# A change to a kernel

A Trainium2 kernel in raw Bass. Each change is traced through the code before it is run; then its result is given, and at the end why.

## The inputs

From the reference program:

~~~python
kernel_name = 'mk_prb_d2_jaxref_r8_04f8fb'
~~~

The reference program's inputs, by name, type and shape:

~~~text
L0_attn_hidden_states: float32 [8, 256, 128]
L0_attn_Wq: float32 [128, 128]
L0_attn_bq: float32 [128]
L0_attn_Wk: float32 [128, 128]
L0_attn_bk: float32 [128]
L0_attn_Wv: float32 [128, 128]
L0_attn_bv: float32 [128]
L0_ffn_router_w: float32 [128, 8]
L0_ffn_router_b: float32 [8]
L0_ffn_w1: float32 [8, 128, 1024]
L0_ffn_b1: float32 [8, 1024]
L0_ffn_w2: float32 [8, 512, 128]
L0_ffn_b2: float32 [8, 128]
L1_attn_Wq: float32 [128, 128]
L1_attn_Wk: float32 [128, 128]
L1_attn_Wv: float32 [128, 128]
L1_attn_Wo: float32 [128, 128]
L1_attn_lambda_q1: float32 [4]
L1_attn_lambda_k1: float32 [4]
L1_attn_lambda_q2: float32 [4]
L1_attn_lambda_k2: float32 [4]
L1_attn_subln_w: float32 [8]
L1_ffn_w_router: float32 [128, 8]
L1_ffn_wi: float32 [8, 128, 512]
L1_ffn_wo: float32 [8, 512, 128]
~~~

## The kernel

This version passes the check below. Parts that the changes do not touch are left out, as marked.

~~~python
import numpy as np
import concourse.bass as bass
from concourse import mybir
from contextlib import ExitStack
F32 = mybir.dt.float32
BF16 = mybir.dt.bfloat16
I32 = mybir.dt.int32
ALU = mybir.AluOpType
ACT = mybir.ActivationFunctionType
AX = mybir.AxisListType
P = 128
NB, SEQ, D = 8, 256, 128
NT = NB * SEQ // P
TPB = SEQ // P
H = 16
HD0 = D // H
HD1 = HD0 // 2
WINDOW = 32
NX = P + WINDOW
E, FF = 8, 512
FC = FF // P
CAP = 64
MT = NT + E - 1
EPS = 1e-5
LAMBDA_INIT = float(0.8 - 0.6 * np.exp(-0.3 * 12))
TERMS = 6
QPART = (0, 0, 0, 1, 1, 2)
KPART = (0, 1, 2, 0, 1, 0)
TERM_RUNS = ((0, 3), (3, 2), (5, 1))
BIG = 1e30
E0_PACE = 0.7
F0 = 2
F1 = 1
E1_PACE = 0.5
GATHER_DELAY = 8
S1 = 1
E0_DELAY = 20
VW = HD0 + 1
VROW = H * VW + 32 - VW
GELU_C = float(np.sqrt(2.0 / np.pi))
GELU_A = 0.044715
class Mark:
    def __init__(self, sem, value):
        self.sem, self.value = sem, value
class Queue:
    def __init__(self, sem):
        self.sem, self.count, self.steps, self.passed = sem, 0, [], {}
    def wait(self, *marks):
        for m in marks:
            if m is None:
                continue
            key = id(m.sem)
            if self.passed.get(key, 0) < m.value:
                self.passed[key] = m.value
                self.steps.append(lambda e, m=m: e.wait_ge(m.sem, m.value))
    def do(self, step):
        self.steps.append(step)
    def mark(self, step):
        self.count += 1
        self.steps.append(lambda e: step(e).then_inc(self.sem, 1))
        return Mark(self.sem, self.count)
    def dma(self, group, step):
        group.n += 16
        self.steps.append(lambda e: step(e).then_inc(group.sem, 16))
    def play(self, engine):
        for step in self.steps:
            step(engine)
class DmaGroup:
    def __init__(self, sem):
        self.sem, self.n = sem, 0
    def done(self):
        return Mark(self.sem, self.n)
class Buffer:
    def __init__(self, ap):
        self.ap, self.free = ap, []
def constants_f32():
    parts = [np.eye(P), np.tile(np.arange(CAP), (P, 1)), np.tile(np.arange(E, 0, -1), (P, 1)),
             np.tile(np.arange(NT) * P, (P, 1)),
             np.tile((np.arange(E)[None, :] <= np.arange(E)[:, None]).ravel(), (P, 1)),
             np.tile(np.arange(MT), (P, 1))]
    return np.concatenate(parts, axis=1).astype(np.float32)
def constants_masks():
    p = np.arange(P)[:, None]
    c = np.arange(NX)[None, :]
    mask = [np.where(np.abs(c - p) <= WINDOW, 0.0, -BIG), np.where(np.abs(c - WINDOW - p) <= WINDOW, 0.0, -BIG)]
    parts = [np.eye(P), (p < np.arange(P)[None, :]), np.ones((P, P))] + mask
    return np.concatenate(parts, axis=1).astype(np.float32)
def build(nc, d):
    ctx = ExitStack()
    with ctx:
        def sb(name, shape, dt=F32):
            return ctx.enter_context(nc.sbuf_tensor(name, shape, dt))
        def sem(name):
            return ctx.enter_context(nc.semaphore(name))
        groups = []
        def group(name):
            groups.append(DmaGroup(sem(name)))
            return groups[-1]
# ... lines 99 to 101 left out
        at = 0
# ... lines 103 to 107 left out
        identb, before, onesb, maskb = cb[:, 0:P], cb[:, P:2 * P], cb[:, 2 * P:3 * P], cb[:, 3 * P:]
# ... lines 109 to 122 left out
        XE = regA[:, 0:4096].rearrange("p (g e c) -> p g e c", e=E, g=NB)
        G = regA[:, 4096:8192].rearrange("p (b f n) -> p b f n", b=2, f=FC)
# ... lines 125 to 133 left out
        xsT = [Buffer(regB[:, 5120 + P * i:5120 + P * (i + 1)]) for i in range(2)]
        tg = [Buffer(regB[:, 5376 + 512 * i:5376 + 512 * (i + 1)]) for i in range(1)]
        ga = [Buffer(regB[:, 5888:6400])]
        gaT = [Buffer(regB[:, 6400:6912])]
        ysb = [Buffer(regB[:, 6912 + P * i:6912 + P * (i + 1)]) for i in range(2)]
        ygat = regB[:, 4608:4608 + NT * P].rearrange("p (t c) -> p t c", c=D)
        bias3 = sb("bias3", [P, 3, 72], BF16)
        biasf = regB[:, 7992:7992 + 144].rearrange("p (k n) -> p k n", k=2)
        Qst = [sb(f"Qst{i}", [P, H, SEQ], BF16)[:, :, :] for i in range(2)]
        Kst = [sb(f"Kst{i}", [P, H, SEQ], BF16)[:, :, :] for i in range(2)]
        Qst.append(xnT[:, :].bitcast(BF16).rearrange("p (h n) -> p h n", h=H))
        Kst.append(xn_tok[:, :, :].bitcast(BF16).rearrange("p t c -> p (t c)").rearrange("p (h n) -> p h n", h=H))
        late_tok = attn_tok[:, 6:16, :].rearrange("p t c -> p (t c)")
        q32s = [Buffer(sb("q32", [P, 512])[:, :]), Buffer(late_tok[:, 0:512])]
        partss = [Buffer(sb("parts", [P, 3, 512], BF16)[:, :, :]),
                  Buffer(late_tok[:, 512:1280].bitcast(BF16).rearrange("p (k n) -> p k n", k=3))]
        V = sb("V", [P, NT, VROW])
        PT = [Buffer(sb(f"PT{i}", [P, 1024])) for i in range(5)]
        OT = [Buffer(sb(f"OT{i}", [P, 512])) for i in range(2)]
        Otok = [Buffer(sb(f"Otok{i}", [P, 2 * TPB, H, VW])) for i in range(2)]
        rec = sb("rec", [P, 2 * TPB * H])
        osc = sb("osc", [P, 2 * TPB * H * HD0])
        sq = sb("sq", [P, TPB * H * HD0])
        ms = sb("ms", [P, TPB * H])
        mbuf = [sb(f"mbuf{i}", [P, TPB, 2 * H]) for i in range(2)]
        M2 = [sb(f"M2{i}", [P, TPB, 2, 2 * H], BF16) for i in range(2)]
        MTs = [Buffer(sb(f"MTs{i}", [64, SEQ], BF16)) for i in range(2)]
        mfree = [[], []]
        stats = sb("stats", [P, NT, 6])
        mv = sb("mv", [P, NT, 2])
# ... lines 164 to 170 left out
        ohf = [sb(f"ohf{k}", [P, NT, E]) for k in range(2)]
        ohb = [sb(f"ohb{k}", [P, NT + 1, E], BF16) for k in range(2)]
        rank = sb("rank", [P, 2 * NT, E])
        cnt = regB[:, 7680:7808].rearrange("p (e t) -> p e t", e=E)
        tiles_of = sb("tiles_of", [P, 2, E])
        posf = sb("posf", [P, NT])
        posi = sb("posi", [P, NT], I32)
        endsc = regB[:, 7808:7808 + MT * E].rearrange("p (t e) -> p t e", e=E)
        tef = sb("tef", [P, MT])
        tei = sb("tei", [P, MT], I32)
        posm = sb("posm", [P, NT, E])
        PS = ctx.enter_context(nc.psum_tensor("PS", [P, 8, 512], F32))
        bankA, bankB = Buffer(PS[:, 0:2, :]), Buffer(PS[:, 2:4, :])
        bankV, bankM, bank6, bank7 = (Buffer(PS[:, i, :]) for i in (4, 5, 6, 7))
        bank_for_ln = [bank7, bankV, bank7, bankV]
        ln_done = {}
        Q6 = [nc.dram_tensor(f"Q6_{L}", (NB // 2, TERMS, D, 2, SEQ), BF16, kind="Internal").ap() for L in range(2)]
        K6 = [nc.dram_tensor(f"K6_{L}", (NB // 2, TERMS, D, 2, SEQ), BF16, kind="Internal").ap() for L in range(2)]
        Mx = [nc.dram_tensor(f"Mx_{L}", (NB, 2, (1, 2)[L] * H, SEQ), BF16, kind="Internal").ap() for L in range(2)]
        B3 = nc.dram_tensor("B3", (3, P, 72), BF16, kind="Internal").ap()
        Xs = nc.dram_tensor("Xs", (MT * P, D), F32, kind="Internal").ap()
        Ys = nc.dram_tensor("Ys", (MT * P, D), F32, kind="Internal").ap()
        g_c, g_w, g_e0, g_e1 = (group(n) for n in ("ld_const", "ld_small", "ld_exp0", "ld_exp1"))
        w_e1 = Mark(g_e1.sem, 32)
        xin = d["x"].rearrange("b (t p) c -> p (b t) c", p=P)
# ... lines 196 to 200 left out
        sp.dma(g_c, lambda e: e.dma_start(cf[:, :], d["cf"]))
        sp.dma(g_c, lambda e: e.dma_start(PT[0].ap[:, 0:3 * P + 2 * NX], d["cb"]))
        for dst, name in ((wsmall[:, :, :], "wsmall"), (wr[:, :, :], "wr"), (rb[:, :], "rb"), (bqk[:, :], "bqk"),
                          (bvb[:, :], "bvb"), (lamv[:, :, :], "lamv"), (subln[:, :], "subln"),
                          (biasf[:, 0, :], "bias")):
            sp.dma(g_w, lambda e, dst=dst, name=name: e.dma_start(dst, d[name]))
        w1_d = d["w1"].rearrange("e p n -> p e n")
        w2_d = d["w2"].rearrange("e (c p) n -> p e c n", p=P)
        loaded, small = g_c.done(), g_w.done()
        pool.do(lambda e: e.memset(lam[:, :], 0.0))
        m_zero = pool.mark(lambda e: e.memset(attn_tok[:, 0:6, :], 0.0))
        m_set = []
# ... lines 213 to 225 left out
        act.wait(loaded)
        consts = act.mark(lambda e: e.copy(cb[:, :], PT[0].ap[:, 0:3 * P + 2 * NX]))
        PT[0].free = [consts]
        for e_ in range(0, E, 2):
            sp.dma(g_e0, lambda e, e_=e_: e.dma_start(w1[:, e_:e_ + 2, :], w1_d[:, e_:e_ + 2, :]))
# ... lines 231 to 269 left out
        def side_by_side(*tasks):
            live = list(tasks)
            while live:
                for t in list(live):
                    if next(t, "end") == "end":
                        live.remove(t)
                yield
        def layer_norm(c, ready, dst_tok, dstT):
            lo, hi = 4 * c, 4 * c + 4
            dve.wait(*ready)
            for i in range(lo, hi):
                a = dve.mark(lambda e, i=i: e.bn_stats(stats[:, i, :], x_tok[:, i, :]))
# ... lines 282 to 294 left out
            bank = bank_for_ln[c % len(bank_for_ln)]
            pe.wait(tok, consts, *bank.free)
            for i in range(4):
                a = pe.mark(lambda e, i=i: e.transpose(bank.ap[:, P * i:P * (i + 1)], dst_tok[:, lo + i, :], ident))
# ... lines 299 to 302 left out
            yield
        def pick_first_max(src, out_f, out_b, ready):
            def bc(t):
                return t.unsqueeze(2).to_broadcast([P, NT, E])
            dve.wait(ready)
            a = dve.mark(lambda e: e.tensor_reduce(mx[:, :], src, AX.X, ALU.max))
            dve.wait(a)
# ... lines 310 to 322 left out
            return a
        def logits(L, c, xT, bank):
            pe.wait(small, ln_done[c][1], *(bank.free if c == 0 else []))
            for i in range(4 * c, 4 * c + 4):
                a = pe.mark(lambda e, i=i: e.matmul(bank.ap[:, E * i:E * (i + 1)], xT[:, P * i:P * (i + 1)],
                                                    wr[:, L, :], start=True, stop=True))
            return a
        def route0():
# ... lines 331 to 336 left out
            bank6.free = [a]
            dve.wait(consts)
            a = yield from pick_first_max(lg[:, :, :], ohf[0][:, :, :], ohb[0][:, 0:NT, :], a)
            yield
# ... lines 341 to 387 left out
        def experts0(te_m, scattered):
            pe.wait(te_m, w_e0, late["bias"], consts)
            loads, reg = {}, {}
            def load(j):
                if j < MT:
                    g = group(f"ld_xs{j}") if j < 4 else loads[j - 4]
                    sp.wait(scattered, *xs[j % 4].free)
                    sp.dma(g, lambda e: e.dma_start(xs[j % 4].ap, Xs[P * j:P * (j + 1), :]))
                    loads[j] = g
                    loads[j, "done"] = g.done()
            def turn(j):
                t = xsT[j % 2]
                pe.wait(loads[j, "done"], *bankM.free)
                a = pe.mark(lambda e: e.transpose(bankM.ap[:, 0:P], xs[j % 4].ap, ident))
                xs[j % 4].free = [a]
                load(j + 4)
                act.wait(a, *t.free)
                bankM.free = [act.mark(lambda e: e.copy(t.ap, bankM.ap[:, 0:P]))]
                reg[j, "xT"] = bankM.free[0]
# ... lines 407 to 423 left out
            def hidden(j):
                t = xsT[j % 2]
                def expert_of(e):
                    reg[j] = e.value_load(tei[0:1, j:j + 1], min_val=0, max_val=E - 1)
                pe.do(expert_of)
                pe.wait(reg[j, "xT"])
                for half, bank in ((1, bank7), (0, bank6)):
                    pe.wait(*bank.free)
                    pe.do(lambda e, half=half, bank=bank: e.matmul(
                        bank.ap, t.ap, w1[:, bass.ds(reg[j], 1), FF * half:FF * (half + 1)], start=True, stop=False))
# ... lines 434 to 446 left out
            def turn_hidden(j):
                pe.wait(reg[j, "g"], *bank7.free)
                for c in range(FC):
                    a = pe.mark(lambda e, c=c: e.transpose(bank7.ap[:, P * c:P * (c + 1)],
                                                           ga[0].ap[:, P * c:P * (c + 1)], ident))
                ga[0].free = [a]
                dve.wait(a, *gaT[0].free)
                gt = dve.mark(lambda e: e.tensor_copy(gaT[0].ap, bank7.ap))
                bank7.free = [gt]
                reg[j, "gT"] = gt
# ... lines 457 to 480 left out
            for c in range(4):
                rows = slice(4 * c, 4 * c + 4)
                dve.wait(st0["gathered", c], *(x_ready.get(i) for i in range(4 * c, 4 * c + 4)))
                a = dve.mark(lambda e, rows=rows: e.tensor_tensor(x_tok[:, rows, :], x_tok[:, rows, :],
                                                                  ygat[:, rows, :], ALU.add))
# ... lines 486 to 494 left out
        x_ready = {}
        def project(L, c, xT, st):
            hd = (HD0, HD1)[L]
            landed = [group(f"terms{L}_{c}_{n}") for n in "qk"]
            def split(which):
# ... lines 500 to 525 left out
                for t, n in TERM_RUNS:
                    src = parts.ap[:, QPART[t]:QPART[t] + 1, :].to_broadcast([P, n, 512]) if which == 0 else (
                        parts.ap[:, 0:n, :])
                    sp.dma(g, lambda e, t=t, n=n, dst=dst, src=src: e.dma_start(
                        dst[c, t:t + n, :, :, :].rearrange("t f b n -> f t (b n)"), src))
                parts.free = [g.done()]
                yield
            yield from side_by_side(split(0), split(1))
            pe.wait(*bankM.free)
            for i in range(4):
                a = pe.mark(lambda e, i=i: e.matmul(bankM.ap[:, P * i:P * (i + 1)],
                                                    xT[:, 512 * c + P * i:512 * c + P * (i + 1)],
                                                    wsmall[:, 3 * L + 2, :], start=True, stop=True))
            st["x_read", c] = a
            vo = V[:, 4 * c:4 * c + 4, 0:H * VW].rearrange("p t (h v) -> p t h v", v=VW)
            dve.wait(a, *(V_read.get(b) for b in (2 * c, 2 * c + 1)))
            for i in range(4):
                vi = bankM.ap[:, P * i:P * (i + 1)].rearrange("p (h v) -> p h v", v=HD0)
                if L == 0:
                    a = dve.mark(lambda e, i=i, vi=vi: e.tensor_tensor(
                        vo[:, i, :, 0:HD0], vi, bvb[:, :].rearrange("p (h v) -> p h v", v=HD0), ALU.add))
                else:
                    a = dve.mark(lambda e, i=i, vi=vi: e.tensor_copy(vo[:, i, :, 0:HD0], vi))
            bankM.free = [a]
            st["V", c] = a
            st["terms", c] = [g.done() for g in landed]
            yield
        V_read = {}
        stack_ready = [None, None, None]
        count = {"pt": 0, "ot": 0, "o": 0, "m": 0}
        def attention(L, st):
            halves = (1, 2)[L]
            rows = TERMS * (HD0, HD1)[L]
            kA = (66, 50)[L]
            kB = kA + 2
            hpu = (2, 1)[L]
            units = H // hpu
            ups = 4 // hpu
            lead = units + (4, 6)[L]
            hh = halves * H
            bankT = (bankM, bankV)[L]
            bankTb = bankT.ap.bitcast(BF16)
            due = {}
            made = []
            groups_of = {}
            def after(slot, step):
                due.setdefault(slot, []).append(step)
            def load_stack(b):
                i = (b + 2 * L) % 3
                key = "stack", i
                g = groups_of.get(key) or group(f"stack{L}_{i}")
                groups_of[key] = g
                sp.wait(*st["terms", b // 2], *stack_ready[i])
                for src, dst in ((Q6[L], Qst[i]), (K6[L], Kst[i])):
                    for r in range(halves):
                        v = src[b // 2, :, :, b % 2, :].rearrange("t (d r h) n -> (t d) r h n", r=halves, h=H)[:, r, :, :]
                        sp.dma(g, lambda e, r=r, dst=dst, v=v: e.dma_start(dst[64 * r:64 * r + rows, :, :], v))
                st["stack", b] = g.done()
            def first(n):
                b, u = divmod(n, units)
                i, Q, K = b % 2, Qst[(b + 2 * L) % 3], Kst[(b + 2 * L) % 3]
                mo = mbuf[i][:, :, 0:hh].rearrange("p q (r h) -> p r q h", r=halves)
                pe.wait(st["stack", b], consts, *bankA.free)
                if L == 0:
                    for s in range(hpu):
                        h = hpu * u + s
                        pe.do(lambda e, s=s: e.matmul(bankA.ap[:, s, 0:2 * NX], identb, maskb, start=True,
                                                      stop=False, skip_group_check=True))
                        for q in range(TPB):
                            k0 = q * (SEQ - NX)
                            a = pe.mark(lambda e, s=s, h=h, q=q, k0=k0: e.matmul(
                                bankA.ap[:, s, NX * q:NX * (q + 1)], Q[0:kA, h, P * q:P * (q + 1)],
                                K[0:kA, h, k0:k0 + NX], start=False, stop=q == 1, skip_group_check=True))
                    src = bankA.ap[:, :, 0:2 * NX].rearrange("p s (q n) -> p s q n", q=2)
                    dst = mbuf[i][:, :, 2 * u:2 * u + 2].rearrange("p q s -> p s q")
                else:
                    for q in range(TPB):
                        for r in range(2):
                            a = pe.mark(lambda e, r=r, q=q: e.matmul(
                                bankA.ap[:, r, SEQ * q:SEQ * (q + 1)], Q[64 * r:64 * r + kA, u, P * q:P * (q + 1)],
                                K[64 * r:64 * r + kA, u, :], start=True, stop=True))
                    src = bankA.ap.rearrange("p r (q n) -> p r q n", q=2)
                    dst = mo[:, :, :, u]
                dve.wait(a, *mfree[i])
                a = dve.mark(lambda e: e.tensor_reduce(dst, src, AX.X, ALU.max))
                bankA.free = [a]
                return a
            def split_max(b, ready):
                i = b % 2
                dve.wait(ready)
                a = dve.mark(lambda e: e.tensor_copy(M2[i][:, :, 0, 0:hh], mbuf[i][:, :, 0:hh]))
                dve.wait(a)
                a = dve.mark(lambda e: e.tensor_tensor(M2[i][:, :, 1, 0:hh], mbuf[i][:, :, 0:hh],
                                                       M2[i][:, :, 0, 0:hh], ALU.subtract))
                mfree[i] = [a]
                return a
            def place_max(b, ready):
                i, t = b % 2, MTs[b % 2]
                pe.wait(ready, *bankT.free)
                for k in range(2):
                    for q in range(TPB):
                        a = pe.mark(lambda e, k=k, q=q: e.transpose(
                            bankTb[32 * k:32 * k + hh, P * q:P * (q + 1)], M2[i][:, q, k, 0:hh], identb))
                dve.wait(a, *t.free)
                for k in range(2):
                    a = dve.mark(lambda e, k=k: e.tensor_copy(t.ap[32 * k:32 * k + hh, :],
                                                              bankTb[32 * k:32 * k + hh, 0:SEQ]))
                bankT.free = [a]
                key = "max", i
                g = groups_of.get(key) or group(f"max{L}_{i}")
                groups_of[key] = g
                sp.wait(a)
                for k in range(2):
                    sp.dma(g, lambda e, k=k: e.dma_start(Mx[L][b, k, :, :], t.ap[32 * k:32 * k + hh, :]))
                sp.wait(g.done())
                Q = Qst[(b + 2 * L) % 3]
                for r in range(halves):
                    sp.dma(g, lambda e, r=r: e.dma_start(Q[64 * r + kA:64 * r + kA + 2, :, :],
                                                         Mx[L][b, :, H * r:H * (r + 1), :]))
                t.free = [g.done()]
                st["max", b] = g.done()
            def second(n):
                b, u = divmod(n, units)
                Q, K = Qst[(b + 2 * L) % 3], Kst[(b + 2 * L) % 3]
                pt = PT[count["pt"] % len(PT)]
                count["pt"] += 1
                pe.wait(st["max", b], *bankB.free)
                if L == 0:
                    for s in range(hpu):
                        h = hpu * u + s
                        pe.do(lambda e, s=s: e.matmul(bankB.ap[:, s, 0:2 * NX], identb, maskb, start=True,
                                                      stop=False, skip_group_check=True))
                        for k in range(TPB):
                            q0 = k * (SEQ - NX)
                            a = pe.mark(lambda e, s=s, h=h, k=k, q0=q0: e.matmul(
                                bankB.ap[:, s, NX * k:NX * (k + 1)], K[0:kB, h, P * k:P * (k + 1)],
                                Q[0:kB, h, q0:q0 + NX], start=False, stop=k == 1, skip_group_check=True))
                    src, w = bankB.ap[:, :, 0:2 * NX], 4 * NX
                else:
                    for k in range(TPB):
                        for r in range(2):
                            a = pe.mark(lambda e, r=r, k=k: e.matmul(
                                bankB.ap[:, r, SEQ * k:SEQ * (k + 1)], K[64 * r:64 * r + kB, u, P * k:P * (k + 1)],
                                Q[64 * r:64 * r + kB, u, :], start=True, stop=True))
                    src, w = bankB.ap, 2 * 512
                if u == units - 1:
                    stack_ready[(b + 2 * L) % 3] = [a]
                    st["last", b] = a
                    if b + 3 < NB:
                        load_stack(b + 3)
                act.wait(a, *pt.free)
                a = act.mark(lambda e: e.activation(pt.ap[:, 0:w].rearrange("p (s n) -> p s n", s=2), src, ACT.Exp))
                bankB.free = [a]
                made.append((pt, a))
            def values(b, grp, mine, slot):
                ot = OT[count["ot"] % 2]
                count["ot"] += 1
                width = SEQ * halves
                pe.wait(st["V", b // 2], *bankV.free, *(m for _, m in mine))
                for k in range(TPB):
                    for c in range(4):
                        pt, _ = mine[c // hpu]
                        h = 4 * grp + c
                        if L == 0:
                            q0 = k * (SEQ - NX)
                            at_ = (c % 2) * 2 * NX + NX * k
                            rhs = pt.ap[:, at_:at_ + NX]
                            out = bankV.ap[32 * c:32 * c + 32, q0:q0 + NX]
                        else:
                            rhs = pt.ap[:, :].rearrange("p (r k n) -> p r k n", r=2, k=2)[:, :, k, :]
                            out = bankV.ap[32 * c:32 * c + 32, :]
                        a = pe.mark(lambda e, k=k, h=h, rhs=rhs, out=out: e.matmul(
                            out, V[:, TPB * b + k, VW * h:VW * h + 32], rhs, start=k == 0, stop=k == 1,
                            skip_group_check=True))
                for pt, _ in mine:
                    pt.free = [a]
                if grp == 3:
                    V_read[b] = a
                act.wait(a, *ot.free)
                a = act.mark(lambda e: e.copy(ot.ap[:, 0:width], bankV.ap[:, 0:width]))
                bankV.free = [a]
                after(slot + 1, lambda: turn(b, grp, ot, a, slot + 1))
            def turn(b, grp, ot, ready, slot):
                nblk = halves * TPB
                o = Otok[(b + L * NB) % 2]
                pe.wait(ready, *bankT.free)
                for k in range(nblk):
                    a = pe.mark(lambda e, k=k: e.transpose(bankT.ap[:, P * k:P * (k + 1)],
# ... lines 714 to 720 left out
                if grp == 3:
                    after(slot + 1, lambda: divide(b, o, a, slot + 1))
            def divide(b, o, ready, slot):
                n = halves * TPB * H
                dve.wait(ready)
                r = dve.mark(lambda e: e.reciprocal(rec[:, 0:n].rearrange("p (k h) -> p k h", h=H),
                                                    o.ap[:, 0:halves * TPB, :, HD0]))
                dve.wait(r)
                num = o.ap[:, 0:halves * TPB, :, 0:HD0].rearrange("p k h v -> p (k h) v")
                rb_ = rec[:, 0:n].unsqueeze(2).to_broadcast([P, n, HD0])
                if L == 0:
                    r = dve.mark(lambda e: e.tensor_tensor(osc[:, 0:SEQ].rearrange("p (k v) -> p k v", v=HD0), num,
                                                           rb_, ALU.mult))
                    o.free = [r]
                    dve.wait(r, *(x_ready.get(TPB * b + t) for t in range(TPB)))
                    xb = x_tok[:, TPB * b:TPB * (b + 1), :].rearrange("p t f -> p (t f)")
                    r = dve.mark(lambda e: e.tensor_tensor(xb, xb, osc[:, 0:SEQ], ALU.add))
                    for t in range(TPB):
                        x_ready[TPB * b + t] = r
                    st["out", b] = r
                    return
                r = dve.mark(lambda e: e.tensor_scalar(rec[:, n // 2:n], rec[:, n // 2:n], lam[:, 13:14], None,
                                                       ALU.mult))
                dve.wait(r)
                m = n // 2 * HD0
                r = dve.mark(lambda e: e.tensor_tensor(osc[:, :].rearrange("p (k v) -> p k v", v=HD0), num, rb_,
                                                       ALU.mult))
                o.free = [r]
                dve.wait(r)
                r = dve.mark(lambda e: e.tensor_tensor(osc[:, 0:m], osc[:, 0:m], osc[:, m:2 * m], ALU.add))
                dve.wait(r)
                r = dve.mark(lambda e: e.tensor_tensor(sq[:, :], osc[:, 0:m], osc[:, 0:m], ALU.mult))
                dve.wait(r)
                r = dve.mark(lambda e: e.tensor_reduce(ms[:, :], sq[:, :].rearrange("p (k v) -> p k v", v=HD0),
                                                       AX.X, ALU.add))
                dve.wait(r)
                r = dve.mark(lambda e: e.tensor_scalar(ms[:, :], ms[:, :], 1.0 / HD0, EPS, ALU.mult, ALU.add))
                pool.wait(r)
                r = pool.mark(lambda e: e.tensor_tensor(ms[:, :], ms[:, :], halfneg[:, :], ALU.pow))
                after(slot + 2, lambda: normed(b, r, slot + 2))
            def normed(b, ready, slot):
                m = TPB * H * HD0
                dve.wait(ready)
                r = dve.mark(lambda e: e.tensor_tensor(
                    sq[:, :].rearrange("p (k v) -> p k v", v=HD0), osc[:, 0:m].rearrange("p (k v) -> p k v", v=HD0),
                    ms[:, :].unsqueeze(2).to_broadcast([P, TPB * H, HD0]), ALU.mult))
                after(slot + 1, lambda: turn_out(b, r))
            def turn_out(b, ready):
                pe.wait(ready, *bankT.free)
                for q in range(TPB):
                    a = pe.mark(lambda e, q=q: e.transpose(bankT.ap[:, P * q:P * (q + 1)],
                                                           sq[:, P * q:P * (q + 1)], ident))
                act.wait(a, *q32s[1].free, *partss[1].free)
                a = act.mark(lambda e: e.copy(attn_tok[:, TPB * b:TPB * (b + 1), :].rearrange("p t f -> p (t f)"),
                                              bankT.ap[:, 0:SEQ]))
                dve.wait(a)
                bankT.free = [a]
                st["out", b] = a
            n, total = -lead, NB * units
            loaded_to = 0
            while n < total or due:
                while loaded_to < min(3, NB) and ("terms", loaded_to // 2) in st and (
                        stack_ready[(loaded_to + 2 * L) % 3] is not None) and (
                        L == 0 or ("clear", (loaded_to + 2) % 3) in st):
                    load_stack(loaded_to)
                    loaded_to += 1
                    yield
                m = n + lead
                if L == 1 and n == 0 and "all" not in st0:
                    yield
                    continue
                if m < total and ("stack", m // units) not in st:
                    yield
                    continue
                if 0 <= n < total:
                    second(n)
                    yield
                if m < total:
                    a = first(m)
                    if m % units == units - 1:
                        s_m = split_max(m // units, a)
                        after(n + 1, lambda b=m // units, s_m=s_m: place_max(b, s_m))
                if 0 <= n < total and n % ups == ups - 1:
                    b, u = divmod(n, units)
                    mine = made[:]
                    made.clear()
                    after(n + 1, lambda b=b, u=u, mine=mine, s_=n + 1: values(b, u // ups, mine, s_))
                for step in due.pop(n, []):
                    step()
                n += 1
                yield
            st["all"] = True
        def route1():
            a = st1["logits", 3]
# ... lines 815 to 818 left out
            dve.wait(a)
            a = dve.mark(lambda e: e.tensor_reduce(mx[:, :], lg[:, :, :], AX.X, ALU.max))
            dve.wait(a)
            mxb = mx[:, :].unsqueeze(2).to_broadcast([P, NT, E])
            a = dve.mark(lambda e: e.tensor_tensor(pr[:, :, :], lg[:, :, :], mxb, ALU.subtract))
            yield
            act.wait(a)
            a = act.mark(lambda e: e.activation(pr[:, :, :], pr[:, :, :], ACT.Exp))
            yield
            dve.wait(a)
            a = dve.mark(lambda e: e.tensor_reduce(mx[:, :], pr[:, :, :], AX.X, ALU.add))
            dve.wait(a)
            a = dve.mark(lambda e: e.reciprocal(mx[:, :], mx[:, :]))
            dve.wait(a)
            a = dve.mark(lambda e: e.tensor_tensor(pr[:, :, :], pr[:, :, :], mxb, ALU.mult))
            a = yield from pick_first_max(lg[:, :, :], ohf[0][:, :, :], ohb[0][:, 0:NT, :], a)
            yield
            dve.wait(a)
            a = dve.mark(lambda e: e.tensor_scalar(tmp8[:, :, :], ohf[0][:, :, :], -BIG, None, ALU.mult))
            dve.wait(a)
            a = dve.mark(lambda e: e.tensor_tensor(lg[:, :, :], lg[:, :, :], tmp8[:, :, :], ALU.add))
            a = yield from pick_first_max(lg[:, :, :], ohf[1][:, :, :], ohb[1][:, 0:NT, :], a)
            ov = [ohb[k][:, 0:NT, :].rearrange("p (g t) e -> p t g e", t=TPB) for k in range(2)]
            pe.wait(a, *bank7.free)
            queue = [(0, 0), (0, 1), (1, 0), (1, 1)]
            for n, (k, t) in enumerate(queue):
                out = bank7.ap[:, 64 * n:64 * n + 64].rearrange("p (g e) -> p g e", e=E)
                pe.do(lambda e, k=k, t=t, out=out, n=n: e.matmul(out, before, ov[k][:, t, :, :], start=True,
                                                               stop=n == 0, skip_group_check=True))
                for m, (k2, t2) in enumerate(queue[:n]):
# ... lines 849 to 869 left out
        CT = [Buffer(tmpA[:, 2 + k, :]) for k in range(2)]
# ... lines 871 to 873 left out
        def one_hot(i, n, routed):
            b = Dm[n % 2]
            dve.wait(routed, *b.free)
            return b, dve.mark(lambda e, b=b, i=i: e.tensor_tensor(
                b.ap.rearrange("p (e c) -> p e c", e=E), iob,
                posm[:, i, :].unsqueeze(2).to_broadcast([P, E, CAP]), ALU.is_equal))
        def experts1(routed):
            banks = (bank6, bank7)
            n = 0
            for g in range(NB):
                bank = banks[g % 2]
                for t in range(TPB):
                    b, a = one_hot(TPB * g + t, n, routed)
                    n += 1
                    yield
                    pe.wait(a, *bank.free)
                    a = pe.mark(lambda e, g=g, t=t, b=b, bank=bank: e.matmul(
                        bank.ap, xn1_tok[:, TPB * g + t, :], b.ap, start=t == 0, stop=t == 1))
# ... lines 892 to 902 left out
            def hidden(j):
                (e_, f), bank, u = divmod(j, FC), banks[j % 2], gq[j % 2]
                pe.wait(ex, w_e1, *bank.free)
                a = pe.mark(lambda e: e.matmul(bank.ap, wi[:, e_, P * f:P * (f + 1)], XE[:, :, e_, :],
                                               start=True, stop=True))
                act.wait(a, *u.free)
                state[j] = act.mark(lambda e: e.activation(u.ap, bank.ap, ACT.Square, scale=float(np.sqrt(GELU_A))))
            def inner(j):
                bank, u = banks[j % 2], gq[j % 2]
                dve.wait(state[j])
                state[j] = dve.mark(lambda e: e.scalar_tensor_tensor(u.ap, u.ap, 1.0, bank.ap, ALU.add, ALU.mult))
            def tanh(j):
                u = gq[j % 2]
                act.wait(state[j])
                state[j] = act.mark(lambda e: e.activation(u.ap, u.ap, ACT.Tanh, scale=GELU_C))
            def outer(j):
                (e_, f), bank, u = divmod(j, FC), banks[j % 2], gq[j % 2]
                dve.wait(state[j], *gfree[e_ % 2])
                a = dve.mark(lambda e: e.scalar_tensor_tensor(G[:, e_ % 2, f, :], u.ap, 1.0, bank.ap,
                                                              ALU.add, ALU.mult))
                bank.free, u.free = [a], [a]
                state[j] = a
            def result(j):
                e_, f = divmod(j, FC)
                pe.wait(state[j], *(bankM.free if f == 0 else []))
                a = pe.mark(lambda e: e.matmul(bankM.ap, wo[:, e_, f, :], G[:, e_ % 2, f, :],
                                               start=f == 0, stop=f == FC - 1))
                if f == FC - 1:
                    gfree[e_ % 2] = [a]
                    act.wait(a)
                    a = act.mark(lambda e: e.mul(XE[:, :, e_, :], bankM.ap.rearrange("p (g c) -> p g c", g=NB), 0.5))
                    bankM.free = [a]
                    experts1.done = a
# ... lines 936 to 1007 left out
        def run(*tasks):
            live = [[t, n, 0.0] for t, n in tasks]
            while live:
                for entry in list(live):
                    entry[2] += entry[1]
                    while entry[2] >= 1:
                        entry[2] -= 1
                        if next(entry[0], "end") == "end":
                            live.remove(entry)
                            break
        st0, st1 = {}, {}
        g_out = group("store_out")
        stack_ready[0] = stack_ready[1] = list(m_set)
        def projections0():
            for c in range(4):
                while c not in ln_done:
                    yield
                yield from project(0, c, xnT, st0)
        def routing0():
            yield from side_by_side(*(layer_norm(c, [x_in[c]], xn_tok, xnT) for c in range(4)))
            yield from route0()
        def front0():
            yield from side_by_side(routing0(), projections0(), set_up_late())
            te_m, scattered = st0["routed"]
            pool.wait(scattered, *(st0["x_read", c] for c in range(4)), te_m)
            pool.do(lambda e: e.memset(Qst[2], 0.0))
            stack_ready[2] = [pool.mark(lambda e: e.memset(Kst[2], -1.0))]
            yield
        def layer0_experts():
            while "routed" not in st0:
                yield
            for _ in range(E0_DELAY):
                yield
            yield from experts0(*st0["routed"])
        def slowly(task, pause):
            while next(task, "end") != "end":
                for _ in range(1 + pause):
                    yield
        def norms1():
            for c in range(4):
                while ("out", 2 * c + 1) not in st0 or ("added", c) not in st0:
                    yield
                ready = [x_ready[i] for i in range(4 * c, 4 * c + 4)]
                yield from slowly(layer_norm(c, ready, xn1_tok, xnT1), S1)
                st1["normed", c] = True
                st1["logits", c] = logits(1, c, xnT1, bank6)
                yield
        def projections1():
            for c in range(4):
                while ("normed", c) not in st1:
                    yield
                yield from slowly(project(1, c, xnT1, st1), S1)
        def front1():
            yield from side_by_side(norms1(), projections1())
        def clear_stacks():
            for b in (5, 6, 7):
                while ("last", b) not in st0:
                    yield
                i = b % 3
                pool.wait(*stack_ready[i])
                stack_ready[i] = [pool.mark(lambda e, i=i: e.memset(Qst[i][0:64, :, :], 0.0))]
                st1["clear", i] = True
                yield
        def layer1_experts():
            while ("logits", 3) not in st1:
                yield
            routed = yield from route1()
            yield from experts1(routed)
            for b in range(NB):
                yield from combine(b, routed)
# ... lines 1078 to 1083 left out
        def _(e):
            sp.play(e)
        @block.gpsimd
        def _(e):
            pool.play(e)
        @block.vector
        def _(e):
            dve.play(e)
        @block.scalar
        def _(e):
            act.play(e)
        @block.tensor
        def _(e):
            pe.play(e)
def kernel(**inputs):
# ... lines 1099 to 1103 left out
    lay = {
# ... lines 1105 to 1110 left out
        "rb": np.tile(a["L0_ffn_router_b"][None, :], (P, 1)),
        "bqk": np.stack([a["L0_attn_bq"][o0], a["L0_attn_bk"][o0]], axis=1),
        "bvb": np.tile(a["L0_attn_bv"][None, :], (P, 1)),
        "lamv": np.tile(np.stack([a["L1_attn_lambda_q1"], a["L1_attn_lambda_k1"], a["L1_attn_lambda_q2"],
                                  a["L1_attn_lambda_k2"]])[None], (P, 1, 1)),
        "subln": np.tile(a["L1_attn_subln_w"], H)[:, None],
# ... lines 1117 to 1121 left out
    d = {k: nc.dram_tensor(f"in_{k}", v.shape, mybir.dt.from_np(v.dtype), kind="ExternalInput").ap()
         for k, v in lay.items()}
    d["out"] = nc.dram_tensor("out", (NB, SEQ, D), F32, kind="ExternalOutput").ap()
# ... lines 1125 to 1128 left out
~~~

## The check

Each version is built for the chip and then run in the instruction-level simulator with its race detector on. The run must end, and the outputs must be finite and agree with the reference within bounds. A version can fail by a data race, a semaphore race, a deadlock, NaN or inf, wrong values, a read of memory that it has not written, or a refusal by the build. The simulator fills memory that was never written with NaN and refuses most reads of bytes that still belong to an earlier tile.

## Change 1, to the kernel above

~~~diff
--- before.py
+++ after.py
@@ -32,9 +32,10 @@
 F0 = 2
 F1 = 1
 E1_PACE = 0.5
-GATHER_DELAY = 8
+GATHER_DELAY = 16
+A1_WAIT = 0
 S1 = 1
-E0_DELAY = 20
+E0_DELAY = 26
 VW = HD0 + 1
 VROW = H * VW + 32 - VW
 GELU_C = float(np.sqrt(2.0 / np.pi))
@@ -180,7 +181,7 @@
         tei = sb("tei", [P, MT], I32)
         posm = sb("posm", [P, NT, E])
         PS = ctx.enter_context(nc.psum_tensor("PS", [P, 8, 512], F32))
-        bankA, bankB = Buffer(PS[:, 0:2, :]), Buffer(PS[:, 2:4, :])
+        bankA, bankB = ([Buffer(PS[:, i + k, :]) for k in range(2)] for i in (0, 2))
         bankV, bankM, bank6, bank7 = (Buffer(PS[:, i, :]) for i in (4, 5, 6, 7))
         bank_for_ln = [bank7, bankV, bank7, bankV]
         ln_done = {}
@@ -584,31 +585,30 @@
             def first(n):
                 b, u = divmod(n, units)
                 i, Q, K = b % 2, Qst[(b + 2 * L) % 3], Kst[(b + 2 * L) % 3]
-                mo = mbuf[i][:, :, 0:hh].rearrange("p q (r h) -> p r q h", r=halves)
-                pe.wait(st["stack", b], consts, *bankA.free)
-                if L == 0:
-                    for s in range(hpu):
+                pe.wait(st["stack", b], consts)
+                for s, bank in enumerate(bankA):
+                    pe.wait(*bank.free)
+                    if L == 0:
                         h = hpu * u + s
-                        pe.do(lambda e, s=s: e.matmul(bankA.ap[:, s, 0:2 * NX], identb, maskb, start=True,
-                                                      stop=False, skip_group_check=True))
+                        pe.do(lambda e, bank=bank: e.matmul(bank.ap[:, 0:2 * NX], identb, maskb, start=True,
+                                                            stop=False, skip_group_check=True))
                         for q in range(TPB):
                             k0 = q * (SEQ - NX)
-                            a = pe.mark(lambda e, s=s, h=h, q=q, k0=k0: e.matmul(
-                                bankA.ap[:, s, NX * q:NX * (q + 1)], Q[0:kA, h, P * q:P * (q + 1)],
+                            a = pe.mark(lambda e, bank=bank, h=h, q=q, k0=k0: e.matmul(
+                                bank.ap[:, NX * q:NX * (q + 1)], Q[0:kA, h, P * q:P * (q + 1)],
                                 K[0:kA, h, k0:k0 + NX], start=False, stop=q == 1, skip_group_check=True))
-                    src = bankA.ap[:, :, 0:2 * NX].rearrange("p s (q n) -> p s q n", q=2)
-                    dst = mbuf[i][:, :, 2 * u:2 * u + 2].rearrange("p q s -> p s q")
-                else:
-                    for q in range(TPB):
+                        src = bank.ap[:, 0:2 * NX].rearrange("p (q n) -> p q n", q=2)
+                        dst = mbuf[i][:, :, h]
+                    else:
                         for r in range(2):
-                            a = pe.mark(lambda e, r=r, q=q: e.matmul(
-                                bankA.ap[:, r, SEQ * q:SEQ * (q + 1)], Q[64 * r:64 * r + kA, u, P * q:P * (q + 1)],
+                            a = pe.mark(lambda e, bank=bank, r=r, q=s: e.matmul(
+                                bank.ap[:, SEQ * r:SEQ * (r + 1)], Q[64 * r:64 * r + kA, u, P * q:P * (q + 1)],
                                 K[64 * r:64 * r + kA, u, :], start=True, stop=True))
-                    src = bankA.ap.rearrange("p r (q n) -> p r q n", q=2)
-                    dst = mo[:, :, :, u]
-                dve.wait(a, *mfree[i])
-                a = dve.mark(lambda e: e.tensor_reduce(dst, src, AX.X, ALU.max))
-                bankA.free = [a]
+                        src = bank.ap.rearrange("p (r n) -> p r n", r=2)
+                        dst = mbuf[i][:, s, 0:hh].rearrange("p (r h) -> p r h", r=halves)[:, :, u]
+                    dve.wait(a, *mfree[i])
+                    a = dve.mark(lambda e, src=src, dst=dst: e.tensor_reduce(dst, src, AX.X, ALU.max))
+                    bank.free = [a]
                 return a
             def split_max(b, ready):
                 i = b % 2
@@ -649,33 +649,35 @@
                 Q, K = Qst[(b + 2 * L) % 3], Kst[(b + 2 * L) % 3]
                 pt = PT[count["pt"] % len(PT)]
                 count["pt"] += 1
-                pe.wait(st["max", b], *bankB.free)
-                if L == 0:
-                    for s in range(hpu):
+                pe.wait(st["max", b])
+                act.wait(*pt.free)
+                for s, bank in enumerate(bankB):
+                    pe.wait(*bank.free)
+                    if L == 0:
                         h = hpu * u + s
-                        pe.do(lambda e, s=s: e.matmul(bankB.ap[:, s, 0:2 * NX], identb, maskb, start=True,
-                                                      stop=False, skip_group_check=True))
+                        pe.do(lambda e, bank=bank: e.matmul(bank.ap[:, 0:2 * NX], identb, maskb, start=True,
+                                                            stop=False, skip_group_check=True))
                         for k in range(TPB):
                             q0 = k * (SEQ - NX)
-                            a = pe.mark(lambda e, s=s, h=h, k=k, q0=q0: e.matmul(
-                                bankB.ap[:, s, NX * k:NX * (k + 1)], K[0:kB, h, P * k:P * (k + 1)],
+                            a = pe.mark(lambda e, bank=bank, h=h, k=k, q0=q0: e.matmul(
+                                bank.ap[:, NX * k:NX * (k + 1)], K[0:kB, h, P * k:P * (k + 1)],
                                 Q[0:kB, h, q0:q0 + NX], start=False, stop=k == 1, skip_group_check=True))
-                    src, w = bankB.ap[:, :, 0:2 * NX], 4 * NX
-                else:
-                    for k in range(TPB):
+                        w = 2 * NX
+                    else:
                         for r in range(2):
-                            a = pe.mark(lambda e, r=r, k=k: e.matmul(
-                                bankB.ap[:, r, SEQ * k:SEQ * (k + 1)], K[64 * r:64 * r + kB, u, P * k:P * (k + 1)],
+                            a = pe.mark(lambda e, bank=bank, r=r, k=s: e.matmul(
+                                bank.ap[:, SEQ * r:SEQ * (r + 1)], K[64 * r:64 * r + kB, u, P * k:P * (k + 1)],
                                 Q[64 * r:64 * r + kB, u, :], start=True, stop=True))
-                    src, w = bankB.ap, 2 * 512
-                if u == units - 1:
-                    stack_ready[(b + 2 * L) % 3] = [a]
-                    st["last", b] = a
-                    if b + 3 < NB:
-                        load_stack(b + 3)
-                act.wait(a, *pt.free)
-                a = act.mark(lambda e: e.activation(pt.ap[:, 0:w].rearrange("p (s n) -> p s n", s=2), src, ACT.Exp))
-                bankB.free = [a]
+                        w = 2 * SEQ
+                    if u == units - 1 and s == 1:
+                        stack_ready[(b + 2 * L) % 3] = [a]
+                        st["last", b] = a
+                        if b + 3 < NB:
+                            load_stack(b + 3)
+                    act.wait(a)
+                    a = act.mark(lambda e, s=s, w=w, bank=bank: e.activation(pt.ap[:, w * s:w * (s + 1)],
+                                                                            bank.ap[:, 0:w], ACT.Exp))
+                    bank.free = [a]
                 made.append((pt, a))
             def values(b, grp, mine, slot):
                 ot = OT[count["ot"] % 2]
@@ -692,7 +694,7 @@
                             rhs = pt.ap[:, at_:at_ + NX]
                             out = bankV.ap[32 * c:32 * c + 32, q0:q0 + NX]
                         else:
-                            rhs = pt.ap[:, :].rearrange("p (r k n) -> p r k n", r=2, k=2)[:, :, k, :]
+                            rhs = pt.ap[:, 2 * SEQ * k:2 * SEQ * (k + 1)]
                             out = bankV.ap[32 * c:32 * c + 32, :]
                         a = pe.mark(lambda e, k=k, h=h, rhs=rhs, out=out: e.matmul(
                             out, V[:, TPB * b + k, VW * h:VW * h + 32], rhs, start=k == 0, stop=k == 1,
@@ -742,27 +744,30 @@
                 r = dve.mark(lambda e: e.tensor_scalar(rec[:, n // 2:n], rec[:, n // 2:n], lam[:, 13:14], None,
                                                        ALU.mult))
                 dve.wait(r)
-                m = n // 2 * HD0
                 r = dve.mark(lambda e: e.tensor_tensor(osc[:, :].rearrange("p (k v) -> p k v", v=HD0), num, rb_,
                                                        ALU.mult))
                 o.free = [r]
+                after(slot + 1, lambda: difference(b, r, slot + 1))
+            half = TPB * H * HD0
+            def difference(b, ready, slot):
+                dve.wait(ready)
+                r = dve.mark(lambda e: e.tensor_tensor(osc[:, 0:half], osc[:, 0:half], osc[:, half:2 * half], ALU.add))
                 dve.wait(r)
-                r = dve.mark(lambda e: e.tensor_tensor(osc[:, 0:m], osc[:, 0:m], osc[:, m:2 * m], ALU.add))
-                dve.wait(r)
-                r = dve.mark(lambda e: e.tensor_tensor(sq[:, :], osc[:, 0:m], osc[:, 0:m], ALU.mult))
-                dve.wait(r)
+                r = dve.mark(lambda e: e.tensor_tensor(sq[:, :], osc[:, 0:half], osc[:, 0:half], ALU.mult))
+                after(slot + 1, lambda: mean_square(b, r, slot + 1))
+            def mean_square(b, ready, slot):
+                dve.wait(ready)
                 r = dve.mark(lambda e: e.tensor_reduce(ms[:, :], sq[:, :].rearrange("p (k v) -> p k v", v=HD0),
                                                        AX.X, ALU.add))
                 dve.wait(r)
                 r = dve.mark(lambda e: e.tensor_scalar(ms[:, :], ms[:, :], 1.0 / HD0, EPS, ALU.mult, ALU.add))
                 pool.wait(r)
                 r = pool.mark(lambda e: e.tensor_tensor(ms[:, :], ms[:, :], halfneg[:, :], ALU.pow))
-                after(slot + 2, lambda: normed(b, r, slot + 2))
+                after(slot + 4, lambda: normed(b, r, slot + 4))
             def normed(b, ready, slot):
-                m = TPB * H * HD0
                 dve.wait(ready)
                 r = dve.mark(lambda e: e.tensor_tensor(
-                    sq[:, :].rearrange("p (k v) -> p k v", v=HD0), osc[:, 0:m].rearrange("p (k v) -> p k v", v=HD0),
+                    sq[:, :].rearrange("p (k v) -> p k v", v=HD0), osc[:, 0:half].rearrange("p (k v) -> p k v", v=HD0),
                     ms[:, :].unsqueeze(2).to_broadcast([P, TPB * H, HD0]), ALU.mult))
                 after(slot + 1, lambda: turn_out(b, r))
             def turn_out(b, ready):
@@ -786,6 +791,9 @@
                     loaded_to += 1
                     yield
                 m = n + lead
+                if L == 1 and n < 0 and "all" not in st0:
+                    for _ in range(A1_WAIT):
+                        yield
                 if L == 1 and n == 0 and "all" not in st0:
                     yield
                     continue
~~~

### Trace

1. The diff, hunk by hunk.
- Constants: GATHER_DELAY 8 to 16, E0_DELAY 20 to 26, new A1_WAIT = 0. They change the emission interleave only.
- bankA and bankB become lists of one-bank Buffers: bankA = PS banks 0, 1; bankB = banks 2, 3, each with its own `free`.
- `first`: loops over the two banks, with one reduce per bank. For L=1 the bank index changes from r to q.
- `second`: the same loop, with one Exp per bank into `pt.ap[:, w*s:w*(s+1)]`. For L=1 the bank index changes from r to k. `act.wait(*pt.free)` moves ahead of the loop.
- `values`: the L=1 rhs becomes `pt.ap[:, 512k:512(k+1)]`.
- `divide` splits into divide, difference and mean_square over three slots. `normed` comes 4 slots after mean_square. Touches osc, sq, ms.
- Main loop: a yield loop over `range(A1_WAIT)`.

2. Constants. `range(0)` yields nothing, so the last hunk is inert. GATHER_DELAY is used in left-out lines, and the part of experts0 that follows E0_DELAY is partly left out; neither is traced. Other uses of bankA and bankB in left-out lines are not visible either.

3. `first`, L=0 (hpu=2, units=8, NX=160). With u=0, s=0 gives h=0 in bank 0 and s=1 gives h=1 in bank 1. With u=7, h is 14 and 15. Each bank takes the mask matmul on columns 0:320 with start=True, then q=0 accumulates on 0:160 and q=1 on 160:320. The src shape is [128,2,160] and the dst `mbuf[i][:, :, h]` is [128,2], the same elements the old `2*u:2*u+2` view gave. All operands start at partition 0, so there is a single row tile. Does DVE read bank 0 while PE writes it? `dve.wait(a, ...)` waits on the last matmul of that bank. The next unit's `pe.wait(*bank.free)` waits on the reduce. While DVE reads bank 0, PE writes bank 1. The returned `a` is the s=1 reduce. The s=0 reduce has count one lower on the same DVE semaphore, and the DVE queue is strict FIFO, so `split_max` is covered.

4. `first`, L=1 (halves=2, kA=50, units=16, hpu=1). For n=0 and s=0 the bank is 0 and q=0:
- r=0 writes `bank.ap[:, 0:256]` from `Q[0:50, 0, 0:128]` and `K[0:50, 0, :]`.
- r=1 writes `bank.ap[:, 256:512]` from `Q[64:114, 0, 0:128]` and `K[64:114, 0, :]`.
Both have start=True and stop=True. The second start clears the bank's written-bits but not its data, and nothing accumulates afterwards, so the values themselves would survive. The dst `mbuf[i][:, s, 0:32]` viewed as (r h), column u, is element 16r+u at q=s. That matches the old `mo[:, r, q, u]`.

5. The suspicion: do the two matmuls of step 4 come from different row tiles and land in one bank unordered? The Trainium skill, TensorE: Matmul & The Clock Gate, states that the row position of a tile follows the partition at which lhsT and rhs start, and that matmuls in distinct row groups run concurrently, a few ns apart. Here r=0 starts at partition 0 and spans 0–49. r=1 starts at partition 64 and spans 64–113. The row groups are disjoint. Both outputs cover partitions 0–127, so all four quadrants of bank 0 are written by both. The Trainium skill, PSUM — Partial Sum Buffer, states that two TensorE writes from different row tiles of one tiling mode into one bank and quadrant raise PSUM_COLLISION, and that software has to synchronise them. Disjoint columns do not help, because the guard is by bank and quadrant rather than by address.

6. Is there a wait between the two? The body of `for r in range(2)` holds only `pe.mark(...)`. It increments the PE semaphore, and no `pe.wait` on that mark precedes r=1. The only PE waits are `st["stack", b]`, `consts` and `bank.free`, all ahead of r=0. In-order start and finish on PE does not prevent overlap in time. The old code wrote `bankA.ap[:, r, ...]`, so row tile 0 wrote only bank 0 and row tile 64 only bank 1. The change puts both row tiles in bank 0 for q=0 and both in bank 1 for q=1. This happens on every unit, from m=0 to m=127. The two writes are unordered accesses to one PSUM bank, and no line closes them.

7. `second`, L=1. With kB=52, r=0 uses `K[0:52]`, `Q[0:52]` into bank 2 columns 0:256, and r=1 uses `K[64:116]`, `Q[64:116]` into bank 2 columns 256:512. There is no wait between them. Bank 3 repeats this for k=1. It is the same conflict, met later than in `first`, which runs lead=22 units ahead.

8. `second`, layout and waits. For L=0, w=320: s=0 fills pt[0:320] and s=1 fills pt[320:640]. `values` reads `at_ = (c%2)*320 + 160k`, which agrees. For L=1, w=512: pt[512k : 512k+512] holds (r, n). The new rhs is 512 contiguous columns in (r, n) order, the same order the old strided view delivered. `act.wait(*pt.free)` precedes both activations on the ACT queue. `made` carries the s=1 Exp, which follows the s=0 Exp on the same queue. `stack_ready` is set at `s == 1` from the last matmul, before `a` is rebound. Matmuls finish in program order, so that mark covers the reads of s=0.

9. The split of `divide` (L=1, ups=4). For batch b, group 3 ends at n=16b+15. Then values runs at 16b+16, turn at +17, divide at +18, difference at +19, mean_square at +20, normed at +24 and turn_out at +25. Does batch b+1 overwrite osc, sq or ms early? Its divide is at 16b+34 and its difference at 16b+35, both after normed(b) and turn_out(b) are emitted. `half` = 2·16·8 = 256, equal to the old m = 32·8. osc is 512 wide and sq is 256 wide. Each new function opens with `dve.wait(ready)`. `turn_out` keeps `dve.wait(a)` on the ACT copy that follows the PE reads of sq, which closes the next write of sq. turn_out at +25 shares bankT = bankV with values. values run at slots ≡ 0 mod 4 and turn at ≡ 1 mod 4, so slot +25 also holds turn(b+1, 1), queued into `due` in slot +24. Both go through `bankT.free` in turn, and no values-to-copy window is open at that point. For the last batch, `while n < total or due` keeps running until slot 137.

10. Weighing. L=0 attention, the pt layout and the divide split close on printed lines. The row-tile writes of steps 5 to 7 are present in the instruction stream on every schedule and have no semaphore between them. The first one met is `first(0)` of layer 1 in bank 0, ahead of those in `second`. The altered delays could expose an ordering fault in left-out code, which is only possible and ranks lower. A refusal at build is not supported by any printed line. The forecast is a PSUM bank conflict reported as a data race. The remaining chance of a pass rests on the detector not separating row tiles.

Verdict before the run: it fails with a data race (chance of passing: 14 in 100).

### Result

The version failed with a data race.

~~~text
PsumBankConflict: PSUM bank conflict (core 0): PE WRITE(PS) and the earlier PE WRITE(PS) both use PSUM bank 0, partitions 0-31, and nothing orders them: the earlier instruction is PE instruction #1540 and engine PE is only synchronized with PE instructions through #1538. PSUM collision: two Tensor Engine matmuls from different row tiles (stationary operands at SBUF partitions 0 and 64, tiling mode 64x128) write the same PSUM bank quadrant (partitions 0-127 and 0-127) without ordering. The PE array runs different row tiles of one tiling mode concurrently; on trn2 this is NRT error 1004 (PSUM_COLLISION) at 4 or more fp32 columns per matmul and silently wrong sums at 1-2 columns.
Prior Instruction I-7306 :  PE Matmult wait:S[stack1_2]>=64 out=[dt.float32@PS_set:[[4096, 128], [1, 256]]] in=[dt.bfloat16@xn_tok_set:[[4096, 50], [1, 256]], dt.bfloat16@xnT_set:[[4096, 50], [1, 128]]] start_tensor_calc=True stop_tensor_calc=True tile_size=(64, 128) tile_position=(0, 0)  update:S[done_pe]++1
Current Instruction I-7307 :  PE Matmult out=[dt.float32@PS_set+256:[[4096, 128], [1, 256]]] in=[dt.bfloat16@xn_tok_set+262144:[[4096, 50], [1, 256]], dt.bfloat16@xnT_set+262144:[[4096, 50], [1, 128]]] start_tensor_calc=True stop_tensor_calc=True tile_size=(64, 128) tile_position=(64, 0)  update:S[done_pe]++1
~~~

## Trying a fix

Steps 5 to 7 found it: the message's bank 0 with tile positions (0, 0) and (64, 0) is `first`, r=0 then r=1. In layer 1 each bank can hold one row tile; indexing banks by r keeps the per-bank pipeline without extra waits. `second` needs the same, `values` its layout.

~~~diff
--- before.py
+++ after.py
@@ -601,10 +601,10 @@
                         dst = mbuf[i][:, :, h]
                     else:
-                        for r in range(2):
-                            a = pe.mark(lambda e, bank=bank, r=r, q=s: e.matmul(
-                                bank.ap[:, SEQ * r:SEQ * (r + 1)], Q[64 * r:64 * r + kA, u, P * q:P * (q + 1)],
+                        for q in range(TPB):
+                            a = pe.mark(lambda e, bank=bank, r=s, q=q: e.matmul(
+                                bank.ap[:, SEQ * q:SEQ * (q + 1)], Q[64 * r:64 * r + kA, u, P * q:P * (q + 1)],
                                 K[64 * r:64 * r + kA, u, :], start=True, stop=True))
-                        src = bank.ap.rearrange("p (r n) -> p r n", r=2)
-                        dst = mbuf[i][:, s, 0:hh].rearrange("p (r h) -> p r h", r=halves)[:, :, u]
+                        src = bank.ap.rearrange("p (q n) -> p q n", q=2)
+                        dst = mbuf[i][:, :, H * s + u]
                     dve.wait(a, *mfree[i])
                     a = dve.mark(lambda e, src=src, dst=dst: e.tensor_reduce(dst, src, AX.X, ALU.max))
@@ -665,7 +665,7 @@
                         w = 2 * NX
                     else:
-                        for r in range(2):
-                            a = pe.mark(lambda e, bank=bank, r=r, k=s: e.matmul(
-                                bank.ap[:, SEQ * r:SEQ * (r + 1)], K[64 * r:64 * r + kB, u, P * k:P * (k + 1)],
+                        for k in range(TPB):
+                            a = pe.mark(lambda e, bank=bank, r=s, k=k: e.matmul(
+                                bank.ap[:, SEQ * k:SEQ * (k + 1)], K[64 * r:64 * r + kB, u, P * k:P * (k + 1)],
                                 Q[64 * r:64 * r + kB, u, :], start=True, stop=True))
                         w = 2 * SEQ
@@ -695,5 +695,5 @@
                             out = bankV.ap[32 * c:32 * c + 32, q0:q0 + NX]
                         else:
-                            rhs = pt.ap[:, 2 * SEQ * k:2 * SEQ * (k + 1)]
+                            rhs = pt.ap[:, :].rearrange("p (r k n) -> p r k n", r=2, k=2)[:, :, k, :]
                             out = bankV.ap[32 * c:32 * c + 32, :]
                         a = pe.mark(lambda e, k=k, h=h, rhs=rhs, out=out: e.matmul(
~~~

In layer 1 the matmuls at partition 0 now write only banks 0 and 2, those at 64 only banks 1 and 3; `bank.free` orders reuse. The reduce covers q and stores element 16s+u for both q. `pt` holds (r, k, n), which the strided view reads. The remaining risk is a second fault in layer 1 that the early stop hid, from the split of `divide` or the altered delays; the traced slots suggest none, so a pass is likely. Chance of passing: 88 in 100.

The patched version passed the check.

The pass confirms that one row tile per bank removes the conflict; the patched version was not run on a chip. It cures the fault and adds no wait. Given up are the change's q and k bank layout and its contiguous `rhs` in `values`, and the row tiles no longer alternate at each matmul. The forecast's "write only banks 0 and 2" holds for `first` and `second`; those in `values` also start at partition 0 and write `bankV`.

## Why change 1 failed

The deciding rule comes from the Trainium skill, PSUM — Partial Sum Buffer: TensorE writes from different row tiles of one tiling mode into one bank quadrant can collide unless software orders them. Before the change `bankA.ap[:, r, ...]` and `bankB.ap[:, r, ...]` protected these lines, one bank per row tile. A chip would be harmed: at 256 fp32 columns the page and the message give error 1004 (not run on hardware).

The trace in hindsight. Steps 5 and 6 decided it: operand partitions 0 and 64, one bank, no wait between the two matmuls. The result settles step 10's doubt: the detector separates row tiles. The failing run did not reach step 7's conflict in banks 2 and 3; the patched version mends it as well. Step 2 left the delays and any other bank uses to left-out lines, and step 9 relied on the partly printed `turn` going through `bankT.free`, whose update there is left out. Step 10 therefore goes too far where it says that the `divide` split closes on printed lines. The patched version passes with the `divide` split, `GATHER_DELAY = 16` and `E0_DELAY = 26` still in it, though no run tested them alone.

To carry over. When a change re-indexes which PSUM bank a matmul writes, list for each bank the start partitions of the operands of its matmuls. Row tiles of one tiling mode that start at different partitions, such as 0 and 64, and write the same quadrants need separate banks or an order between the writes, such as a semaphore wait, even on disjoint columns.
